# A change to a kernel

A Trainium2 kernel in raw Bass. Each change is traced through the code before it is run; then its result is given, and at the end why.

## The kernel

This version passes the check below. Parts that the changes do not touch are left out, as marked.

~~~python
from contextlib import ExitStack
import concourse.bass as bass
from concourse import mybir
F32 = mybir.dt.float32
BF16 = mybir.dt.bfloat16
I32 = mybir.dt.int32
U32 = mybir.dt.uint32
ALU = mybir.AluOpType
ACT = mybir.ActivationFunctionType
AX_X = mybir.AxisListType.X
P = 128
EPS = 1e-5
DEG_EPS = 1e-6
def build(nc, x, x_t, adj_t, w_gnn, b_gate, wg_t, b_router, w1b_t, w2_t, b2, out):
    B, _, TD = x.shape
    D = P
    T = TD // D
    N = P * T
    NE = wg_t.shape[1]
    H = w2_t.shape[1] // NE
    HC = H // P
# ... lines 22 to 37 stand in the diff
            return ctx.enter_context(nc.sbuf_tensor(name, shape, dt))
        def ps(name, shape):
            return ctx.enter_context(nc.psum_tensor(name, shape, F32))
        def sem(name):
            return ctx.enter_context(nc.semaphore(name))
# ... lines 43 to 50 left out
        before = sb("before", [P, P], BF16)
# ... lines 52 to 54 left out
        adj_sb = sb("adj_sb", [P, 2, T * N])
        x1 = sb("x1", [P, B * TD])
        x_t_sb = sb("x_t_sb", [P, 2, N])
        f_hom = sb("f_hom", [P, T, D])
        het_gate = sb("het_gate", [P, 2, T, 2 * D])
        col_sum = sb("col_sum", [P, N])
# ... lines 61 to 64 left out
        mean_var = sb("mean_var", [P, 2, T, 2])
# ... lines 66 to 75 left out
        chosen = sb("chosen", [P, K, T, NE])
        picked = sb("picked", [P, T, NE], BF16)
        place = sb("place", [P, T, NE])
# ... lines 79 to 85 stand in the diff
        def in_adj(buf, n):
            at = used[buf]
            used[buf] += n
# ... lines 89 to 114 stand in the diff
        bank = [ps(f"bank{i}", [P, 512]) for i in range(8)]
        hom_ps = bank[0:2]
# ... lines 117 to 120 left out
        rank_ps, total_ps = bank[7][:, 0:T * NE], bank[7][:, 128:128 + NE]
        s_const = sem("s_const")
# ... lines 123 to 129 stand in the diff
        stats_ready = [sem(f"stats_ready{i}") for i in range(2)]
# ... lines 131 to 137 stand in the diff
        hom_ready, hom_read = sem("hom_ready"), sem("hom_read")
        x1_ready = sem("x1_ready")
# ... lines 140 to 144 left out
        slots_ready, shift_ready, copied = sem("slots_ready"), sem("shift_ready"), sem("copied")
# ... lines 146 to 156 stand in the diff
        y_ready, y_biased, y_scaled = sem("y_ready"), sem("y_biased"), sem("y_scaled")
        returned = [sem(f"returned{i}") for i in range(R)]
        y_loaded = [sem(f"y_loaded{i}") for i in range(2)]
        out_ready = sem("out_ready")
# ... lines 161 to 239 stand in the diff
            pool.memset(ones_bf[:, :], 1.0).then_inc(pool_chain, 1)
            pool.memset(ones_f[:, :], 1.0)
            pool.memset(minus_half[:, :], -0.5)
            pool.wait_ge(pool_chain, 2)
            pool.affine_select(out=ident[:, :], in_=ident[:, :], compare_op=ALU.not_equal, fill=1.0, base=0,
                               pattern=[[-1, P]], channel_multiplier=1)
            pool.affine_select(out=before[:, :], in_=ones_bf[:, :], compare_op=ALU.is_gt, fill=0.0, base=0,
# ... lines 247 to 256 stand in the diff
            last.then_inc(pool_const, 1)
            def held():
                pool.sem_inc(pool_waits, 1)
            def rstd_of(ln, b):
                pool.sem_clear(pool_chain)
                pool.wait_ge(stats_ready[ln], b + 1)
                held()
                pool.tensor_scalar(rstd[:, ln, :], mean_var[:, ln, :, 1], EPS, None, ALU.add).then_inc(pool_chain, 1)
                pool.wait_ge(pool_chain, 1)
                pool.tensor_tensor(rstd[:, ln, :], rstd[:, ln, :], minus_half[:, :], ALU.pow
                                   ).then_inc(rstd_ready[ln], 1)
            def degree_norm(b, par):
                pool.sem_clear(pool_chain)
                pool.wait_ge(deg_read, b + 1)
                pool.tensor_tensor(norm[:, par, :], deg_sb[:, :], minus_half[:, :], ALU.pow).then_inc(pool_chain, 1)
                pool.wait_ge(pool_chain, 1)
# ... lines 273 to 275 left out
            def second_shift(b):
# ... lines 277 to 280 left out
                pool.wait_ge(pool_chain, 1)
                pool.tensor_scalar(shift[:, :], shift[:, :], -1.0, None, ALU.mult).then_inc(shift_ready, 1)
            def scatter(b, par, which, first=False):
                if first:
                    pool.wait_ge(slots_ready, b + 1)
                    held()
                for n in which:
                    k, t = n // T, n % T
# ... lines 289 to 294 stand in the diff
                if prev > 1:
                    scatter(b - 2, par, range(6, K * T))
                if nxt:
# ... lines 298 to 302 left out
                if prev:
                    scatter(b - 1, 1 - par, range(4, 6))
            rstd_of(0, 0)
            degree_norm(0, 0)
# ... lines 307 to 342 stand in the diff
        def _(pe):
# ... lines 344 to 359 left out
            def ranks(b):
# ... lines 361 to 363 left out
                for s in range(1, T):
                    pe.matmul(rank_ps[:, s * NE:], ones_bf[:, :], flat[:, 0:(T - s) * NE], start=False,
                              stop=(s == T - 1), skip_group_check=True)
                for t in range(T):
                    m = pe.matmul(total_ps, ones_bf[:, :], picked[:, t, :], start=(t == 0), stop=(t == T - 1),
# ... lines 369 to 375 stand in the diff
                    m = pe.matmul(deg_ps[:, t:t + 1], col_sum[:, t * P:(t + 1) * P], ones_f[:, 0:1],
                                  start=True, stop=True)
                m.then_inc(deg_summed, 1)
            def project(b, par, r):
                pe.wait_ge(x_loaded[par], 32 * (r + 1))
                for t in range(T):
                    if not isinstance(b, int) or b * T + t >= 2:
# ... lines 383 to 413 stand in the diff
            pe.matmul(w_sum_ps, ones_f[:, :], w_raw[:, :], start=True, stop=True).then_inc(w_summed, 1)
# ... lines 415 to 427 left out
            def tile_step(i, c):
                tau = R * i + c
                known = isinstance(tau, int)
                t = tau + 2
                if not known or t < TILES:
                    s = (c + 2) % R
                    pe.wait_ge(rt_loaded[s], 16 * (i + (c + 2) // R + 1))
                    pe.transpose(bank[c % 2][:, 0:P], rt[:, s, 0:D], ident[:, :]).then_inc(rt_turned, 1)
                t = tau - 1
                if not known or t >= 0:
                    col = pe.value_load(tab_w2[0:1, cols(t, 1)], min_val=0, max_val=(NE - 1) * H)
                    for half in range(2):
                        pe.wait_ge(h_t_ready[half], t + 1)
                    if not known or t >= 2:
                        pe.wait_ge(y_biased, t - 1)
                    for j in range(HC):
                        m = pe.matmul(bank[6 + (c + 1) % 2][:, 0:D], h_t[:, (c + 1) % 2, j * P:(j + 1) * P],
                                      w2_sb[:, cols(col + j * D, D)], start=(j == 0), stop=(j == HC - 1))
# ... lines 446 to 463 stand in the diff
                for h in range(2):
# ... lines 465 to 473 stand in the diff
                                   scale=rstd[:, 0, t:t + 1]).then_inc(proj_read, 1)
            def hom_evac(b, par, h):
                act.wait_ge(hom_ready, 2 * b + h + 1)
# ... lines 477 to 484 left out
            def second_norm(b, par, r):
# ... lines 486 to 488 left out
                for t in range(T):
                    m = act.activation(payload[:, par, 0, t, 0:D], x1[:, cols(b * TD + t * D, D)], ACT.Identity,
                                       bias=shift[:, t:t + 1], scale=rstd[:, 1, t:t + 1])
# ... lines 492 to 508 left out
            def step(b, par, r, prev=True, nxt=True):
# ... lines 510 to 513 left out
                elu_exp(b, 0)
# ... lines 515 to 525 stand in the diff
            with act.Fori(1, B // 2 - 1) as i:
# ... lines 527 to 531 left out
            def tile_step(i, c):
                tau = R * i + c
                known = isinstance(tau, int)
                t = tau - 1
                if not known or t >= 0:
                    act.wait_ge(y_biased, t + 1)
                    act.activation(y_out[:, (c - 1) % R, :], y_b[:, (c + 1) % 2, :], ACT.Copy,
                                   scale=rt[:, (c - 1) % R, D + 1:D + 2]).then_inc(y_scaled, 1)
                t = tau + 2
                if not known or t < TILES:
                    act.wait_ge(rt_turned, t + 1)
                    act.activation(rt_t[:, c % 2, :], bank[c % 2][:, 0:P], ACT.Copy).then_inc(rt_t_ready, 1)
                t = tau + 1
                if not known or 0 <= t < TILES:
                    act.wait_ge(h_ready[0], t + 1)
# ... lines 547 to 559 stand in the diff
            steps = [0]
            def fresh():
                dve.sem_clear(dve_chain)
                steps[0] = 0
            def link(ins):
                steps[0] += 1
                ins.then_inc(dve_chain, 1)
                dve.wait_ge(dve_chain, steps[0])
            def row_stats(b, par, ln, r=None):
                fresh()
                if ln == 0:
                    dve.wait_ge(x_loaded[par], 32 * (r + 1))
                else:
                    dve.wait_ge(x1_ready, 2 * (b + 1))
                dve.sem_inc(dve_waits, 1)
                for t in range(T):
                    last = dve.bn_stats(stats[:, ln, t, :], x1[:, cols(b * TD + t * D, D)])
                link(last)
# ... lines 578 to 589 stand in the diff
                dve.tensor_tensor(g, g, b_gate_sb[:, :].rearrange("p (o d) -> p o d", o=1).broadcast_to((P, T, D)),
                                  ALU.add).then_inc(gate_biased, 1)
            def degree(b):
                dve.wait_ge(deg_summed, b + 1)
                dve.tensor_scalar(deg_sb[:, :], deg_ps, DEG_EPS, None, ALU.add).then_inc(deg_read, 1)
# ... lines 595 to 614 left out
            def route(b, par):
# ... lines 616 to 642 left out
                prob = [payload[:, par, k, :, D + 1] for k in range(K)]
                link(dve.reciprocal(prob[0], p_sum[:, :]))
                dve.tensor_tensor(prob[1], p_exp[:, :], prob[0], ALU.mult)
# ... lines 646 to 670 stand in the diff
                    degree(b + 1)
# ... lines 672 to 676 left out
            dve.wait_ge(w_summed, 1)
# ... lines 678 to 684 stand in the diff
            step(2, 0, 1)
# ... lines 686 to 722 stand in the diff
                known = isinstance(tau, int)
                t = tau - 1
                if not known or t >= 0:
                    s = (c - 1) % R
                    if not known or t >= R:
                        dve.wait_ge(returned[s], 16 * (i + (c - 1) // R))
                    dve.tensor_copy(dest[:, s:s + 1], rt[:, s, D:D + 1].bitcast(I32))
                    col = dve.value_load(tab_e[0:1, cols(t, 1)], min_val=0, max_val=(NE - 1) * D)
                    dve.wait_ge(y_ready, t + 1)
                    if not known or t >= 2:
                        dve.wait_ge(y_scaled, t - 1)
                    dve.tensor_tensor(y_b[:, (c + 1) % 2, :], bank[6 + (c + 1) % 2][:, 0:D],
                                      b2_sb[:, cols(col, D)], ALU.add).then_inc(y_biased, 1)
                t = tau + 1
                if not known or 0 <= t < TILES:
                    dve.wait_ge(h_ready[1], t + 1)
                    for j in range(HC // 2):
# ... lines 740 to 756 stand in the diff
    import concourse.bacc as bacc
# ... lines 758 to 760 left out
    ne, h, _ = L0_ffn_W1.shape
    c = np.ascontiguousarray
    rows = lambda a: c(np.broadcast_to(np.asarray(a).reshape(1, -1), (P, a.size)))
# ... lines 764 to 785 left out
~~~

## The check

Each version is built for the chip and then run in the instruction-level simulator with its race detector on. The run must end, and the outputs must be finite and agree with the reference within bounds. A version can fail by a data race, a semaphore race, a deadlock, NaN or inf, wrong values, a read of memory that it has not written, or a refusal by the build. The simulator fills memory that was never written with NaN and refuses most reads of bytes that still belong to an earlier tile.

## Change 1, to the kernel above

~~~diff
--- before.py
+++ after.py
@@ -22,16 +22,23 @@
     WB = H + HC
     K = 2
     TOK = B * N
+    G = 2
+    GB = B // G
     REG = TOK + P
-    FULL = K * TOK // P
-    TILES = FULL + NE
-    SPARE = TILES - FULL
+    GROWS = NE * REG
+    FULL = K * TOK // P // G
+    GT = FULL + NE
+    TILES = G * GT
+    SPARE = GT - FULL
     ROW = D + 2
     GN = 3 * D
-    R, W = 8, 4
+    R = 8
+    TURNS = TILES // R
+    C_TURN = TURNS // G + 4
     HALF = T // 2
-    routed = nc.dram_tensor("routed", (NE * REG + SPARE * P, ROW), F32, kind="Internal").ap()
-    expert_out = nc.dram_tensor("expert_out", (K * TOK + (NE + SPARE) * P, D), F32, kind="Internal").ap()
+    QT = 4
+    routed = nc.dram_tensor("routed", (G * GROWS + SPARE * P, ROW), F32, kind="Internal").ap()
+    expert_out = nc.dram_tensor("expert_out", (K * TOK + (G * NE + SPARE) * P, D), F32, kind="Internal").ap()
     expert_out_kb = expert_out[0:K * TOK, :].rearrange("(k b p t) d -> k b p (t d)", k=K, b=B, p=P)
     with ExitStack() as ctx:
         def sb(name, shape, dt=F32):
@@ -79,7 +86,9 @@
         place_k = sb("place_k", [P, K, T, NE])
         slot_f = sb("slot_f", [P, K, T])
         slot = sb("slot", [P, 2, K, T], I32)
-        next_row = sb("next_row", [P, NE])
+        next_row = sb("next_row", [P, (B + 1) * NE])
+        group_at = sb("group_at", [P, B])
+        pad_rows = sb("pad_rows", [P, NE, ROW])
         p_exp = sb("p_exp", [P, T])
         p_sum = sb("p_sum", [P, T])
         used = [0, 0]
@@ -89,26 +98,27 @@
             assert used[buf] <= T * N
             return adj_sb[:, buf, at:at + n]
         b2_sb = in_adj(0, NE * D)
-        pad_rows = in_adj(0, NE * ROW).rearrange("p (e r) -> p e r", r=ROW)
-        spare_rows = in_adj(0, SPARE * ROW).rearrange("p (e r) -> p e r", r=ROW)
-        pad_slot = in_adj(0, NE).bitcast(I32)
         y_in = in_adj(0, 2 * K * TD).rearrange("p (s k n) -> p s k n", s=2, k=K)
-        tile_iota = in_adj(1, TILES)
         rt = in_adj(1, R * ROW).rearrange("p (s r) -> p s r", r=ROW)
-        w1 = in_adj(1, W * WB).rearrange("p (s n) -> p s n", s=W)
+        w1 = in_adj(1, R * WB).rearrange("p (s n) -> p s n", s=R)
         rt_t = in_adj(1, 2 * P).rearrange("p (s n) -> p s n", s=2)
         h_t = in_adj(1, 2 * H).rearrange("p (s n) -> p s n", s=2)
         y_b = in_adj(1, 2 * D).rearrange("p (s n) -> p s n", s=2)
         y_out = in_adj(1, R * D).rearrange("p (s n) -> p s n", s=R)
         dest = in_adj(1, R).bitcast(I32)
         part_iota = sb("part_iota", [P, 1])
+        pad_slot = sb("pad_slot", [P, G, NE], I32)
+        tile_iota = sb("tile_iota", [P, GT])
+        upto = sb("upto", [P, NE, NE])
         count_i = sb("count_i", [P, NE], I32)
         tiles_e = sb("tiles_e", [P, NE])
+        tiles_upto = sb("tiles_upto", [P, NE, NE])
         tiles_end = sb("tiles_end", [P, NE])
-        skip_e = sb("skip_e", [P, NE])
-        reach = sb("reach", [P, TILES])
-        tile_e = sb("tile_e", [P, TILES])
-        tile_row = sb("tile_row", [P, TILES])
+        row_of = sb("row_of", [P, NE + 1])
+        row_step = sb("row_step", [P, NE])
+        reach = sb("reach", [P, GT, NE])
+        tile_e = sb("tile_e", [P, GT])
+        tile_row = sb("tile_row", [P, GT])
         tab_w2 = sb("tab_w2", [P, TILES], I32)
         tab_e = sb("tab_e", [P, TILES], I32)
         tab_row = sb("tab_row", [P, TILES], I32)
@@ -123,7 +133,8 @@
         s_wexp = sem("s_wexp")
         s_bias = sem("s_bias")
         x_loaded = [sem(f"x_loaded{i}") for i in range(2)]
-        adj_loaded = [sem(f"adj_loaded{i}") for i in range(2)]
+        adj_loaded = [[sem(f"adj_loaded{i}_{q}") for q in range(QT)] for i in range(2)]
+        adj_used = sem("adj_used")
         iotas = sem("iotas")
         pool_const = sem("pool_const")
         dve_const = sem("dve_const")
@@ -131,7 +142,7 @@
         rstd_ready = [sem(f"rstd_ready{i}") for i in range(2)]
         w_summed, w_centred = sem("w_summed"), sem("w_centred")
         turned, x2n_t_ready = sem("turned"), sem("x2n_t_ready")
-        sum_ready = sem("sum_ready")
+        sum_parts = sem("sum_parts")
         deg_summed, deg_read, norm_ready = sem("deg_summed"), sem("deg_read"), sem("norm_ready")
         projected, proj_read = sem("projected"), sem("proj_read")
         gate_biased, gate_ready = sem("gate_biased"), sem("gate_ready")
@@ -146,11 +157,11 @@
         scattered = [sem(f"scattered{i}") for i in range(2)]
         dve_chain, pool_chain = sem("dve_chain"), sem("pool_chain")
         dve_waits, pool_waits = sem("dve_waits"), sem("pool_waits")
-        spares_written = sem("spares_written")
+        spares_ready, spares_written = sem("spares_ready"), sem("spares_written")
         pads_ready, pads_written = sem("pads_ready"), sem("pads_written")
         pad_slots_ready, tables_ready = sem("pad_slots_ready"), sem("tables_ready")
         rt_loaded = [sem(f"rt_loaded{i}") for i in range(R)]
-        w1_loaded = [sem(f"w1_loaded{i}") for i in range(W)]
+        w1_loaded = [sem(f"w1_loaded{i}") for i in range(R)]
         rt_turned, rt_t_ready = sem("rt_turned"), sem("rt_t_ready")
         h_ready = [sem("h_ready_act"), sem("h_ready_dve")]
         h_t_ready = [sem("h_t_ready_act"), sem("h_t_ready_dve")]
@@ -161,79 +172,112 @@
         stored = sem("stored")
         assert P == D, "a tile's table entry tab_e serves rows of w1b_t and columns of b2_sb"
         block = ctx.enter_context(nc.Block())
-        def run_tiles(eng, tile_step, first):
+        def run_tiles(eng, tile_step, first, cuts=(), between=None):
             for c in range(R + first, R):
                 tile_step(-1, c)
             tile_step(0, 0)
             for c in range(1, R + 1):
                 tile_step(0, c)
-            with eng.Fori(1, TILES // R - 1) as i:
-                for c in range(1, R + 1):
-                    tile_step(i, c)
+            ends = [1, *cuts, TURNS - 1]
+            for a, z in zip(ends, ends[1:]):
+                if a > 1:
+                    between(a)
+                with eng.Fori(a, z) as i:
+                    for c in range(1, R + 1):
+                        tile_step(i, c)
             for c in range(1, R + 1):
-                tile_step(TILES // R - 1, c)
-        QTR = T * N // 4
+                tile_step(TURNS - 1, c)
+        QTR = T * N // QT
         def cols(at, n):
             return bass.ds(at, n)
         @block.sync
         def _(sp):
-            def load(b, par, r):
+            def load_rows(b, par, r):
                 if not isinstance(b, int) or b >= 2:
-                    sp.wait_ge(hom_ready, 2 * (b - 1))
+                    sp.wait_ge(projected, T * (b - 1))
                 sp.dma_start(x1[:, cols(b * TD, TD)], x[bass.ds(b, 1), :, :].rearrange("b p n -> (b p) n")
                              ).then_inc(x_loaded[par], 16)
                 sp.dma_start(x_t_sb[:, par, :], x_t[bass.ds(b, 1), :, :].rearrange("b p n -> (b p) n")
                              ).then_inc(x_loaded[par], 16)
-                for q in range(4):
+            def load_adj(b, par):
+                for q in range(QT):
+                    if not isinstance(b, int) or b >= 2:
+                        sp.wait_ge(adj_used, QT * (b - 2) + q + 1)
                     sp.dma_start(adj_sb[:, par, q * QTR:(q + 1) * QTR],
                                  adj_t[bass.ds(b, 1), :, q * QTR:(q + 1) * QTR].rearrange("b p n -> (b p) n")
-                                 ).then_inc(adj_loaded[par], 16)
-            load(0, 0, 0)
+                                 ).then_inc(adj_loaded[par][q], 16)
+            load_rows(0, 0, 0)
             for dst, src in ((w_raw, w_gnn), (b_gate_sb, b_gate), (wg_sb, wg_t), (b_router_sb, b_router)):
                 sp.dma_start(dst[:, :], src).then_inc(s_const, 16)
-            load(1, 1, 0)
+            load_adj(0, 0)
+            load_rows(1, 1, 0)
+            load_adj(1, 1)
             sp.dma_start(w2_sb[:, :], w2_t).then_inc(s_wexp, 16)
+            sp.wait_ge(spares_ready, 1)
+            for j in range(SPARE):
+                sp.dma_start(routed[G * GROWS + j * P:G * GROWS + (j + 1) * P, :], pad_rows[:, j, :]
+                             ).then_inc(spares_written, 16)
             with sp.Fori(1, B // 2) as r:
-                load(2 * r, 0, r)
-                load(2 * r + 1, 1, r)
+                for par in range(2):
+                    load_rows(2 * r + par, par, r)
+                    load_adj(2 * r + par, par)
             sp.wait_ge(hom_ready, 2 * (B - 1))
             sp.dma_start(b2_sb, b2).then_inc(s_bias, 16)
-            sp.wait_ge(pads_ready, 1)
-            for j in range(SPARE):
-                sp.dma_start(routed[NE * REG + j * P:NE * REG + (j + 1) * P, :], spare_rows[:, j, :]
-                             ).then_inc(spares_written, 16)
-            sp.wait_ge(tables_ready, 1)
-            for par in range(2):
-                sp.wait_ge(scattered[par], 16 * K * T * B // 2)
-            sp.wait_ge(pads_written, 16 * NE)
-            sp.wait_ge(spares_written, 16 * SPARE)
-            def load_tile(t, s):
-                row = sp.value_load(tab_row[0:1, cols(t, 1)], min_val=0, max_val=NE * REG + (SPARE - 1) * P)
-                sp.dma_start(rt[:, s, :], routed[bass.ds(row, P), :]).then_inc(rt_loaded[s], 16)
-                e = sp.value_load(tab_e[0:1, cols(t, 1)], min_val=0, max_val=(NE - 1) * P)
-                if not isinstance(t, int) or t >= W:
-                    sp.wait_ge(h_t_ready[0], t - W + 1)
-                    sp.wait_ge(h_t_ready[1], t - W + 1)
-                sp.dma_start(w1[:, s % W, :], w1b_t[bass.ds(e, P), :]).then_inc(w1_loaded[s % W], 16)
-            for t in range(R):
-                load_tile(t, t)
-            with sp.Fori(1, TILES // R) as i:
+            def table(i, tab, most):
+                return nc.values_load_multi_w_load_instructions(
+                    tab[0:1, cols(R * i, R)], engines=(mybir.EngineType.SP,), min_val=0, max_val=most,
+                    skip_runtime_bounds_check_because="the table's entries lie in these bounds for any routing"
+                )[1]
+            def load_turn(i):
+                rows = table(i, tab_row, G * GROWS + (SPARE - 1) * P)
+                experts = table(i, tab_e, (NE - 1) * P)
                 for s in range(R):
-                    sp.wait_ge(y_scaled, R * (i - 1) + s + 1)
-                    load_tile(R * i + s, s)
-            for s in range(R):
-                sp.wait_ge(returned[s], 16 * (TILES // R))
+                    if not isinstance(i, int) or i >= 1:
+                        sp.wait_ge(y_scaled, R * (i - 1) + s + 1)
+                    sp.dma_start(rt[:, s, :], routed[bass.ds(rows[s], P), :]).then_inc(rt_loaded[s], 16)
+                    sp.dma_start(w1[:, s, :], w1b_t[bass.ds(experts[s], P), :]).then_inc(w1_loaded[s], 16)
+            def group_routed(g):
+                sp.wait_ge(tables_ready, g + 1)
+                for par in range(2):
+                    sp.wait_ge(scattered[par], 16 * K * T * GB // 2 * (g + 1))
+                sp.wait_ge(pads_written, 16 * NE * (g + 1))
             def load_y(b, par):
+                if not isinstance(b, int) or b >= 2:
+                    sp.wait_ge(out_ready, b - 1)
                 for k in range(K):
                     sp.dma_start(y_in[:, par, k, :],
                                  expert_out_kb[k, bass.ds(b, 1), :, :].rearrange("b p n -> (b p) n")
                                  ).then_inc(y_loaded[par], 16)
-            load_y(0, 0)
-            load_y(1, 1)
-            with sp.Fori(1, B // 2) as r:
-                for par in range(2):
-                    sp.wait_ge(out_ready, 2 * (r - 1) + par + 1)
-                    load_y(2 * r + par, par)
+            def load_y_from(b0, then=lambda b: None):
+                if b0 == 0:
+                    for b in range(2):
+                        load_y(b, b)
+                        then(b)
+                    b0 = 2
+                    turns = GB // 2 - 1
+                else:
+                    turns = GB // 2
+                with sp.Fori(0, turns) as r:
+                    for par in range(2):
+                        load_y(b0 + 2 * r + par, par)
+                        then(b0 + 2 * r + par)
+            group_routed(0)
+            sp.wait_ge(spares_written, 16 * SPARE)
+            sp.wait_ge(hom_ready, 2 * B)
+            load_turn(0)
+            with sp.Fori(1, TURNS // G) as i:
+                load_turn(i)
+            group_routed(1)
+            with sp.Fori(TURNS // G, C_TURN - 1) as i:
+                load_turn(i)
+            for s in range(R):
+                sp.wait_ge(returned[s], 16 * (TURNS // G))
+            load_y_from(0, lambda b: load_turn(C_TURN - 1 + b))
+            with sp.Fori(C_TURN - 1 + GB, TURNS) as i:
+                load_turn(i)
+            for s in range(R):
+                sp.wait_ge(returned[s], 16 * TURNS)
+            load_y_from(GB)
         @block.gpsimd
         def _(pool):
             pool.memset(ident[:, :], 0.0).then_inc(pool_chain, 1)
@@ -247,10 +291,21 @@
                                pattern=[[1, P]], channel_multiplier=-1)
             pool.iota(iota_e[:, :], pattern=[[1, NE]], base=0, channel_multiplier=0,
                       allow_small_or_imprecise_dtypes=True)
-            pool.iota(next_row[:, :], pattern=[[REG, NE]], base=0, channel_multiplier=0,
+            pool.iota(next_row[:, 0:NE], pattern=[[REG, NE]], base=0, channel_multiplier=0,
                       allow_small_or_imprecise_dtypes=True)
             pool.iota(part_iota[:, :], pattern=[[0, 1]], base=0, channel_multiplier=1,
                       allow_small_or_imprecise_dtypes=True)
+            pool.iota(tile_iota[:, :], pattern=[[1, GT]], base=0, channel_multiplier=0,
+                      allow_small_or_imprecise_dtypes=True)
+            for g in range(G):
+                pool.memset(group_at[:, g * GB:(g + 1) * GB], float(g * GROWS))
+            pool.memset(pad_rows[:, :, :], 0.0).then_inc(pool_chain, 1)
+            pool.memset(upto[:, :, :], 0.0).then_inc(pool_chain, 1)
+            pool.wait_ge(pool_chain, 4)
+            for e in range(NE):
+                pool.memset(upto[:, e, 0:e + 1], 1.0)
+            pool.iota(pad_rows[:, :, D:D + 1].bitcast(I32), pattern=[[P, NE], [0, 1]], base=K * TOK + G * NE * P,
+                      channel_multiplier=1).then_inc(spares_ready, 1)
             for par in range(2):
                 last = pool.iota(payload[:, par, :, :, D:D + 1].bitcast(I32), pattern=[[TOK, K], [1, T], [0, 1]], base=(par - 2) * N,
                                  channel_multiplier=T)
@@ -289,6 +344,20 @@
                     pool.indirect_dma_start(
                         routed[:, :], bass.IndirectOffsetOnAxis(ap=slot[:, par, k, t:t + 1], axis=0),
                         payload[:, par, k, t, :], None).then_inc(scattered[par], 16)
+            def pad_ids(g):
+                if g == 0:
+                    pool.wait_ge(spares_written, 16 * SPARE)
+                else:
+                    pool.wait_ge(pads_written, 16 * NE * g)
+                pool.iota(pad_rows[:, :, D:D + 1].bitcast(I32), pattern=[[P, NE], [0, 1]],
+                          base=K * TOK + g * NE * P, channel_multiplier=1).then_inc(pads_ready, 1)
+            def pad(g, e):
+                if e == 0:
+                    pool.wait_ge(pads_ready, g + 1)
+                    pool.wait_ge(pad_slots_ready, g + 1)
+                pool.indirect_dma_start(
+                    routed[:, :], bass.IndirectOffsetOnAxis(ap=pad_slot[:, g, e:e + 1], axis=0),
+                    pad_rows[:, e, :], None).then_inc(pads_written, 16)
             def step(b, par, prev=1, nxt=True):
                 if nxt:
                     rstd_of(0, b + 1)
@@ -307,36 +376,36 @@
             step(0, 0, prev=0)
             step(1, 1, prev=1)
             step(2, 0, prev=2)
+            pad_ids(0)
             with pool.Fori(1, B // 2 - 1) as i:
                 step(2 * i + 1, 1, prev=2)
                 step(2 * i + 2, 0, prev=2)
+            for e in range(NE):
+                pad(0, e)
             step(B - 1, 1, prev=2, nxt=False)
             scatter(B - 2, 0, range(6, K * T))
-            pool.wait_ge(hom_ready, 2 * B)
-            pool.sem_clear(pool_chain)
-            pool.memset(pad_rows, 0.0).then_inc(pool_chain, 1)
-            pool.memset(spare_rows, 0.0).then_inc(pool_chain, 1)
-            pool.wait_ge(pool_chain, 2)
-            pool.iota(pad_rows[:, :, D:D + 1].bitcast(I32), pattern=[[P, NE], [0, 1]], base=K * TOK,
-                      channel_multiplier=1)
-            pool.iota(spare_rows[:, :, D:D + 1].bitcast(I32), pattern=[[P, SPARE], [0, 1]],
-                      base=K * TOK + NE * P, channel_multiplier=1).then_inc(pads_ready, 1)
-            pool.iota(tile_iota, pattern=[[1, TILES]], base=0, channel_multiplier=0,
-                      allow_small_or_imprecise_dtypes=True).then_inc(iotas, 1)
-            scatter(B - 1, 1, range(K * T), first=True)
-            pool.wait_ge(pads_ready, 1)
-            pool.wait_ge(pad_slots_ready, 1)
-            for e in range(NE):
-                pool.indirect_dma_start(
-                    routed[:, :], bass.IndirectOffsetOnAxis(ap=pad_slot[:, e:e + 1], axis=0),
-                    pad_rows[:, e, :], None).then_inc(pads_written, 16)
             def send(t, s):
                 pool.wait_ge(y_scaled, t + 1)
                 held()
                 pool.indirect_dma_start(
                     expert_out[:, :], bass.IndirectOffsetOnAxis(ap=dest[:, s:s + 1], axis=0),
                     y_out[:, s, :], None).then_inc(returned[s], 16)
-            with pool.Fori(0, TILES // R) as i:
+            def late(n):
+                if n < K * T:
+                    scatter(B - 1, 1, range(n, n + 1), first=(n == 0))
+                else:
+                    if n == K * T:
+                        pad_ids(1)
+                    pad(1, n - K * T)
+            LATE_TURNS = 4
+            every = LATE_TURNS * R / (K * T + NE)
+            n = 0
+            for t in range(LATE_TURNS * R):
+                send(t, t % R)
+                while n < K * T + NE and n * every < t + 1:
+                    late(n)
+                    n += 1
+            with pool.Fori(LATE_TURNS, TURNS) as i:
                 for s in range(R):
                     send(R * i + s, s)
         @block.tensor
@@ -369,7 +438,7 @@
                                   skip_group_check=True)
                 m.then_inc(ranked, 1)
             def degree(b):
-                pe.wait_ge(sum_ready, b + 1)
+                pe.wait_ge(sum_parts, QT * (b + 1))
                 if not isinstance(b, int) or b >= 2:
                     pe.wait_ge(scores_ready, b - 1)
                 for t in range(T):
@@ -383,31 +452,37 @@
                         pe.wait_ge(proj_read, T * b + t - 1)
                     pe.matmul(proj_ps[t % 2][:, 0:GN], x_t_sb[:, par, t * P:(t + 1) * P], w_gnn_sb[:, :],
                               start=True, stop=True).then_inc(projected, 1)
-            def aggregate(b, par, tiles, wait=False, done=False):
-                h = tiles[0] // HALF
-                if wait:
-                    if not isinstance(b, int) or b >= 1:
+            def aggregate(b, par, h, blocks):
+                for c in blocks:
+                    if h == 0:
+                        pe.wait_ge(proj_read, T * b + c + 1)
+                    if c == 0 and (not isinstance(b, int) or b >= 1):
                         pe.wait_ge(hom_read, 2 * (b - 1) + h + 1)
-                for t in tiles:
-                    for c in range(T):
-                        if t == 0:
-                            pe.wait_ge(proj_read, T * b + c + 1)
-                        at = (c * T + t) * P
-                        m = pe.matmul(hom_ps[h][:, (t % HALF) * P:(t % HALF + 1) * P], adj_sb[:, par, at:at + P],
-                                      f_hom[:, c, :], start=(c == 0), stop=(c == T - 1))
-                if done:
-                    m.then_inc(hom_ready, 1)
+                    for j in range(HALF):
+                        at = (c * T + h * HALF + j) * P
+                        m = pe.matmul(hom_ps[h][:, j * P:(j + 1) * P], adj_sb[:, par, at:at + P],
+                                      f_hom[:, c, :], start=(c == 0 and j == 0), stop=(c == T - 1),
+                                      skip_group_check=True)
+                    if h == 1 and c % 2 == 1:
+                        m.then_inc(adj_used, 1)
+                    if c == T - 1 and h == 0:
+                        m.then_inc(hom_ready, 1)
+                    if c == T - 1 and h == 1:
+                        pe.wait_ge(adj_used, QT * (b + 1))
+                        pe.sem_inc(hom_ready, 1)
             def step(b, par, r, prev=True, nxt=True):
-                aggregate(b, par, range(0, HALF), wait=True, done=True)
+                aggregate(b, par, 0, range(T))
                 if prev:
                     turn_x2n(b - 1, 1 - par)
                     router(b - 1)
-                aggregate(b, par, range(HALF, T - 2), wait=True)
+                aggregate(b, par, 1, range(0, 4))
                 if prev:
                     ranks(b - 1)
-                aggregate(b, par, range(T - 2, T), done=True)
+                aggregate(b, par, 1, range(4, 6))
                 if nxt:
                     degree(b + 1)
+                aggregate(b, par, 1, range(6, T))
+                if nxt:
                     project(b + 1, 1 - par, r + par)
             pe.wait_ge(pool_const, 1)
             pe.wait_ge(s_const, 64)
@@ -446,18 +521,18 @@
                     m.then_inc(y_ready, 1)
                 t = tau + 1
                 if not known or 0 <= t < TILES:
-                    pe.wait_ge(w1_loaded[(c + 1) % W], 16 * (R // W * i + (c + 1) // W + 1))
+                    pe.wait_ge(w1_loaded[(c + 1) % R], 16 * (i + (c + 1) // R + 1))
                     pe.wait_ge(rt_t_ready, t + 1)
                     for half in range(2):
                         for j in range(HC // 2):
                             n = half * HC // 2 + j
                             m = pe.matmul(bank[2 + 2 * ((c + 1) % 2) + half][:, j * P:(j + 1) * P],
-                                          w1[:, (c + 1) % W, n * P:(n + 1) * P], rt_t[:, (c + 1) % 2, :],
+                                          w1[:, (c + 1) % R, n * P:(n + 1) * P], rt_t[:, (c + 1) % 2, :],
                                           start=True, stop=True)
                         m.then_inc(h_ready[half], 1)
             pe.wait_ge(tables_ready, 1)
             pe.wait_ge(s_wexp, 16)
-            run_tiles(pe, tile_step, -2)
+            run_tiles(pe, tile_step, -2, (TURNS // G,), lambda i: pe.wait_ge(tables_ready, 2))
         @block.scalar
         def _(act):
             def turned_evac(b):
@@ -465,9 +540,10 @@
                     act.wait_ge(turned, 2 * b + h + 1)
                     act.activation(x2n_t[:, h * HALF * P:(h + 1) * HALF * P], turn_ps[h][:, :], ACT.Copy
                                    ).then_inc(x2n_t_ready, 1)
-            def project_evac(b, par):
-                act.wait_ge(norm_ready, b + 1)
-                for t in range(T):
+            def project_evac(b, par, tiles):
+                if tiles[0] == 0:
+                    act.wait_ge(norm_ready, b + 1)
+                for t in tiles:
                     act.wait_ge(projected, T * b + t + 1)
                     act.activation(f_hom[:, t, :], proj_ps[t % 2][:, 0:D], ACT.Copy, scale=rstd_norm[:, t:t + 1])
                     act.activation(het_gate[:, par, t, :], proj_ps[t % 2][:, D:GN], ACT.Copy,
@@ -515,11 +591,13 @@
                 if prev:
                     prob_exp(b - 1)
                 hom_evac(b, par, 1)
+                if nxt:
+                    project_evac(b + 1, 1 - par, range(0, 3))
                 elu_exp(b, 1)
                 if nxt:
-                    project_evac(b + 1, 1 - par)
+                    project_evac(b + 1, 1 - par, range(3, T))
                 second_norm(b, par, r)
-            project_evac(0, 0)
+            project_evac(0, 0, range(T))
             step(0, 0, 0, prev=False)
             step(1, 1, 0)
             step(2, 0, 1)
@@ -547,13 +625,22 @@
                     for j in range(HC // 2):
                         m = act.activation(h_t[:, (c + 1) % 2, j * P:(j + 1) * P],
                                            bank[2 + 2 * ((c + 1) % 2)][:, j * P:(j + 1) * P], ACT.Relu,
-                                           bias=w1[:, (c + 1) % W, H + j:H + j + 1])
+                                           bias=w1[:, (c + 1) % R, H + j:H + j + 1])
                     m.then_inc(h_t_ready[0], 1)
-            run_tiles(act, tile_step, -2)
-            with act.Fori(0, B) as b:
+            def store(b):
                 act.wait_ge(out_ready, b + 1)
                 act.dma_start(out[bass.ds(b, 1), :, :].rearrange("b p n -> (b p) n"), x1[:, cols(b * TD, TD)]
                               ).then_inc(stored, 16)
+            def step_and_store(i, c):
+                tile_step(i, c)
+                if c == R // 2 and storing[0]:
+                    store(i - (C_TURN + 1))
+            storing = [False]
+            def start_storing(i):
+                storing[0] = True
+            run_tiles(act, step_and_store, -2, (C_TURN + 1,), start_storing)
+            with act.Fori(GB, B) as b:
+                store(b)
             act.wait_ge(stored, 16 * B)
         @block.vector
         def _(dve):
@@ -578,12 +665,18 @@
                 for t in range(T):
                     last = dve.bn_aggr(mean_var[:, ln, t, :], stats[:, ln, t, :])
                 last.then_inc(stats_ready[ln], 1)
-            def column_sums(b, par, r):
-                dve.wait_ge(adj_loaded[par], 64 * (r + 1))
-                if not isinstance(b, int) or b >= 1:
-                    dve.wait_ge(deg_summed, b)
-                dve.tensor_reduce(col_sum[:, :], adj_sb[:, par, :].rearrange("p (c n) -> p n c", c=T),
-                                  AX_X, ALU.add).then_inc(sum_ready, 1)
+            def column_sums(b, par, r, q):
+                a = adj_sb[:, par, :].rearrange("p (c n) -> p c n", c=T)
+                fresh()
+                dve.wait_ge(adj_loaded[par][q], 16 * (r + 1))
+                if q == 0:
+                    if not isinstance(b, int) or b >= 1:
+                        dve.wait_ge(deg_summed, b)
+                    dve.tensor_tensor(col_sum[:, :], a[:, 0, :], a[:, 1, :], ALU.add).then_inc(sum_parts, 1)
+                    return
+                dve.wait_ge(sum_parts, QT * b + q)
+                link(dve.tensor_tensor(col_sum[:, :], col_sum[:, :], a[:, 2 * q, :], ALU.add))
+                dve.tensor_tensor(col_sum[:, :], col_sum[:, :], a[:, 2 * q + 1, :], ALU.add).then_inc(sum_parts, 1)
             def gate_bias(b, par):
                 dve.wait_ge(proj_read, T * (b + 1))
                 g = het_gate[:, par, :, D:2 * D]
@@ -646,25 +739,68 @@
             def place_rows(b, par):
                 fresh()
                 dve.wait_ge(ranked, b + 1)
-                nr = next_row[:, :].rearrange("p (o e) -> p o e", o=1).broadcast_to((P, T, NE))
+                now = next_row[:, cols(b * NE, NE)]
+                nr = now.rearrange("p (o e) -> p o e", o=1).broadcast_to((P, T, NE))
                 link(dve.tensor_tensor(place[:, :, :], rank_ps.rearrange("p (t e) -> p t e", t=T), nr, ALU.add))
-                dve.tensor_tensor(next_row[:, :], next_row[:, :], total_ps, ALU.add)
+                dve.tensor_tensor(next_row[:, cols((b + 1) * NE, NE)], now, total_ps, ALU.add)
                 pl = place[:, :, :].rearrange("p (o t) e -> p o t e", o=1).broadcast_to((P, K, T, NE))
                 link(dve.tensor_tensor(place_k[:, :, :, :], chosen[:, :, :, :], pl, ALU.mult))
                 link(dve.tensor_reduce(slot_f[:, :, :], place_k[:, :, :, :], AX_X, ALU.add))
                 dve.wait_ge(copied, b + 1)
-                dve.tensor_copy(slot[:, par, :, :], slot_f[:, :, :]).then_inc(slots_ready, 1)
+                dve.tensor_scalar(slot[:, par, :, :], slot_f[:, :, :], group_at[:, cols(b, 1)], None, ALU.add
+                                  ).then_inc(slots_ready, 1)
             route_r = [None]
+            def tile_table(g):
+                first, end = next_row[:, g * GB * NE:][:, 0:NE], next_row[:, (g + 1) * GB * NE:][:, 0:NE]
+                at = group_at[:, g * GB:g * GB + 1]
+                dve.wait_ge(slots_ready, (g + 1) * GB)
+                fresh()
+                dve.scalar_tensor_tensor(pad_slot[:, g, :], end, at, part_iota[:, 0:1].broadcast_to((P, NE)),
+                                         ALU.add, ALU.add).then_inc(pad_slots_ready, 1)
+                link(dve.tensor_tensor(tiles_e[:, :], end, first, ALU.subtract))
+                link(dve.tensor_scalar(count_i[:, :], tiles_e[:, :], float(P - 1), None, ALU.add))
+                link(dve.tensor_scalar(count_i[:, :], count_i[:, :], 7, None, ALU.logical_shift_right))
+                link(dve.tensor_copy(tiles_e[:, :], count_i[:, :]))
+                link(dve.tensor_tensor(tiles_upto[:, :, :], upto[:, :, :],
+                                       tiles_e[:, :].rearrange("p (o f) -> p o f", o=1).broadcast_to((P, NE, NE)),
+                                       ALU.mult))
+                link(dve.tensor_reduce(tiles_end[:, :], tiles_upto[:, :, :], AX_X, ALU.add))
+                link(dve.tensor_tensor(tiles_e[:, :], tiles_e[:, :], tiles_end[:, :], ALU.subtract))
+                link(dve.scalar_tensor_tensor(row_of[:, 0:NE], tiles_e[:, :], float(P), first, ALU.mult, ALU.add))
+                dve.tensor_scalar(row_of[:, NE:NE + 1], tiles_end[:, NE - 1:NE], -float(P), float(G * GROWS),
+                                  ALU.mult, ALU.add)
+                link(dve.tensor_scalar(row_of[:, 0:NE], row_of[:, 0:NE], at, None, ALU.add))
+                link(dve.tensor_tensor(row_step[:, :], row_of[:, 1:NE + 1], row_of[:, 0:NE], ALU.subtract))
+                wide = (P, GT, NE)
+                link(dve.tensor_tensor(reach[:, :, :], tile_iota[:, :].rearrange("p (t o) -> p t o", o=1).broadcast_to(wide),
+                                       tiles_end[:, :].rearrange("p (o e) -> p o e", o=1).broadcast_to(wide), ALU.is_ge))
+                dve.tensor_reduce(tile_e[:, :], reach[:, :, :], AX_X, ALU.add)
+                link(dve.tensor_tensor(reach[:, :, :], reach[:, :, :],
+                                       row_step[:, :].rearrange("p (o e) -> p o e", o=1).broadcast_to(wide), ALU.mult))
+                link(dve.tensor_reduce(tile_row[:, :], reach[:, :, :], AX_X, ALU.add))
+                link(dve.scalar_tensor_tensor(tile_row[:, :], tile_iota[:, :], float(P), tile_row[:, :],
+                                              ALU.mult, ALU.add))
+                mine = slice(g * GT, (g + 1) * GT)
+                dve.tensor_scalar(tab_w2[:, mine], tile_e[:, :], float(NE - 1), float(H), ALU.min, ALU.mult)
+                dve.tensor_scalar(tab_e[:, mine], tile_e[:, :], float(NE - 1), float(P), ALU.min, ALU.mult)
+                dve.tensor_scalar(tab_row[:, mine], tile_row[:, :], row_of[:, 0:1], None, ALU.add
+                                  ).then_inc(tables_ready, 1)
             def step(b, par, r, prev=True, nxt=True):
-                gate_bias(b, par)
+                def sums(q):
+                    if nxt:
+                        column_sums(b + 1, 1 - par, r + par, q)
                 if nxt:
                     row_stats(b + 1, 1 - par, 0, r + par)
-                    column_sums(b + 1, 1 - par, r + par)
+                gate_bias(b, par)
+                sums(0)
                 combine(b, par, 0)
+                sums(1)
                 if prev:
                     route_r[0] = r - 1 + par
                     route(b - 1, 1 - par)
                 residual(b, 0)
+                sums(2)
+                sums(3)
                 if prev:
                     place_rows(b - 1, 1 - par)
                 if nxt:
@@ -678,7 +814,8 @@
             dve.scalar_tensor_tensor(w_gnn_sb[:, :], w_sum_ps, -1.0 / D, w_raw[:, :], ALU.mult, ALU.add
                                      ).then_inc(w_centred, 1)
             row_stats(0, 0, 0, 0)
-            column_sums(0, 0, 0)
+            for q in range(QT):
+                column_sums(0, 0, 0, q)
             degree(0)
             step(0, 0, 0, prev=False)
             step(1, 1, 0)
@@ -686,37 +823,10 @@
             with dve.Fori(1, B // 2 - 1) as i:
                 step(2 * i + 1, 1, i)
                 step(2 * i + 2, 0, i + 1)
+            tile_table(0)
             step(B - 1, 1, B // 2 - 1, nxt=False)
             route(B - 1, 1)
             place_rows(B - 1, 1)
-            dve.wait_ge(slots_ready, B)
-            dve.wait_ge(iotas, 1)
-            dve.tensor_scalar(pad_slot, next_row[:, :], part_iota[:, 0:1], None, ALU.add).then_inc(pad_slots_ready, 1)
-            fresh()
-            for e in range(NE):
-                last = dve.tensor_scalar(count_i[:, e:e + 1], next_row[:, e:e + 1], float(P - 1 - e * REG), None,
-                                         ALU.add)
-            link(last)
-            link(dve.tensor_scalar(count_i[:, :], count_i[:, :], 7, None, ALU.logical_shift_right))
-            link(dve.tensor_copy(tiles_e[:, :], count_i[:, :]))
-            link(dve.tensor_copy(tiles_end[:, 0:1], tiles_e[:, 0:1]))
-            for e in range(1, NE):
-                link(dve.tensor_tensor(tiles_end[:, e:e + 1], tiles_end[:, e - 1:e], tiles_e[:, e:e + 1], ALU.add))
-            link(dve.tensor_scalar(skip_e[:, :], tiles_e[:, :], -float(P), float(REG), ALU.mult, ALU.add))
-            dve.tensor_scalar(tile_e[:, :], tile_iota, tiles_end[:, 0:1], None, ALU.is_ge)
-            link(dve.tensor_scalar(tile_row[:, :], tile_iota, float(P), None, ALU.mult))
-            for e in range(NE):
-                if e:
-                    dve.scalar_tensor_tensor(tile_e[:, :], tile_iota, tiles_end[:, e:e + 1], tile_e[:, :],
-                                             ALU.is_ge, ALU.add)
-                link(dve.tensor_scalar(reach[:, :], tile_iota, tiles_end[:, e:e + 1], skip_e[:, e:e + 1],
-                                       ALU.is_ge, ALU.mult))
-                link(dve.tensor_tensor(tile_row[:, :], tile_row[:, :], reach[:, :], ALU.add))
-            link(dve.tensor_scalar(tile_e[:, :], tile_e[:, :], float(NE - 1), None, ALU.min))
-            dve.tensor_scalar(tab_w2[:, :], tile_e[:, :], float(H), None, ALU.mult)
-            dve.tensor_scalar(tab_e[:, :], tile_e[:, :], float(P), None, ALU.mult)
-            dve.tensor_copy(tab_row[:, :], tile_row[:, :]).then_inc(tables_ready, 1)
-            dve.wait_ge(tables_ready, 1)
             dve.wait_ge(s_bias, 16)
             def tile_step(i, c):
                 tau = R * i + c
@@ -740,17 +850,37 @@
                         n = HC // 2 + j
                         m = dve.tensor_scalar(h_t[:, (c + 1) % 2, n * P:(n + 1) * P],
                                               bank[3 + 2 * ((c + 1) % 2)][:, j * P:(j + 1) * P],
-                                              w1[:, (c + 1) % W, H + n:H + n + 1], 0.0, ALU.add, ALU.max)
+                                              w1[:, (c + 1) % R, H + n:H + n + 1], 0.0, ALU.add, ALU.max)
                     m.then_inc(h_t_ready[1], 1)
-            run_tiles(dve, tile_step, -1)
-            with dve.Fori(0, B // 2) as r:
+            def add_rows(b, par, r, part, parts):
+                n = TD // parts
+                fresh()
+                dve.wait_ge(y_loaded[par], 16 * K * (r + 1))
+                at = slice(part * n, (part + 1) * n)
+                xb = x1[:, cols(b * TD + part * n, n)]
+                link(dve.tensor_tensor(y_in[:, par, 0, at], y_in[:, par, 0, at], y_in[:, par, 1, at], ALU.add))
+                last = dve.tensor_tensor(xb, xb, y_in[:, par, 0, at], ALU.add)
+                if part == parts - 1:
+                    last.then_inc(out_ready, 1)
+            tile_step(-1, R - 1)
+            tile_step(0, 0)
+            tile_table(1)
+            for c in range(1, R + 1):
+                tile_step(0, c)
+            with dve.Fori(1, C_TURN) as i:
+                for c in range(1, R + 1):
+                    tile_step(i, c)
+            with dve.Fori(0, GB // 2) as r:
                 for par in range(2):
-                    b = 2 * r + par
-                    fresh()
-                    dve.wait_ge(y_loaded[par], 16 * K * (r + 1))
-                    xb = x1[:, cols(b * TD, TD)]
-                    link(dve.tensor_tensor(y_in[:, par, 0, :], y_in[:, par, 0, :], y_in[:, par, 1, :], ALU.add))
-                    dve.tensor_tensor(xb, xb, y_in[:, par, 0, :], ALU.add).then_inc(out_ready, 1)
+                    for c in range(1, R + 1):
+                        tile_step(C_TURN + 2 * r + par, c)
+                        if c % 2 == 0:
+                            add_rows(2 * r + par, par, r, c // 2 - 1, R // 2)
+            for c in range(1, R + 1):
+                tile_step(TURNS - 1, c)
+            with dve.Fori(GB // 2, B // 2) as r:
+                for par in range(2):
+                    add_rows(2 * r + par, par, r, 0, 1)
 def kernel(x, adj, L0_gnn_W_t, L0_gnn_b_t, L0_gnn_W_h, L0_gnn_theta, L0_ffn_Wg, L0_ffn_bg, L0_ffn_W1, L0_ffn_b1,
            L0_ffn_W2, L0_ffn_b2):
     import numpy as np
~~~

### Trace

1. Hunks in order.
 - Sizes: G=2 groups. GB, GROWS, FULL, GT, TILES, TURNS and C_TURN are redefined, and `routed` and `expert_out` grow.
 - SBUF: `next_row` holds B+1 snapshots. `group_at`, `upto`, `row_of` and `row_step` are new. `w1` has R slots in adj buffer 1; `pad_rows`, `pad_slot` and `tile_iota` leave the adj buffers.
 - Semaphores: `adj_loaded` per quarter, `adj_used`, `sum_parts`, `spares_ready`, and R of `w1_loaded`.
 - SP: split loads, `load_turn`, `group_routed`, and `load_y_from` interleaved with tile loads.
 - Pool: early constants, two pad rounds, and the last batch's scatters among sends.
 - PE: aggregation block by block, with a cut in `run_tiles`.
 - ACT: split `project_evac`, and stores inside the tile turns.
 - DVE: column sums by quarter, `tile_table(g)`, and `add_rows` inside the tile turns.

2. Numbers. Eight column blocks (four quarters of two) give T=8, HALF=4. DVE runs turn 0, turns 1..C_TURN-1, GB turns from C_TURN, then TURNS-1, so full coverage needs TURNS-1 = C_TURN+GB. With FULL=16·GB this gives GB+NE/8=5. NE=8 and B=8 fit, with GB=4. So GT=72, TILES=144, TURNS=18, C_TURN=13, and 13+4=17 agrees. The steps below use these values.

3. Is an adjacency quarter overwritten early? `load_adj(b)` waits for `adj_used` at `QT * (b - 2) + q + 1`. For b=2, q=0 that is 1, reached when h=1, c=1 of batch 0 completes. The h=0 reads of the same blocks are earlier on PE, and the Trainium skill's TensorE page has matmuls completing in program order. The DVE reads precede PE's `wait_ge(sum_parts, QT * (b + 1))`. For b=7, q=3 the wait is 24, the last quarter of batch 5. Closed.

4. PSUM flags in `aggregate`. Each hom bank now opens with `start=(c == 0 and j == 0)`. For j=1..3 at c=0 the bits of their own columns are clear, so they overwrite; for c≥1 they add. The PSUM page gives exactly this idiom for groups with disjoint columns. Correct here. `hom_ready` is raised to 2b+2 by `sem_inc` only after `wait_ge(adj_used, QT * (b + 1))`, hence after completion.

5. Does the split `project_evac` overwrite `f_hom` early? It follows `hom_evac(b, par, 1)`, whose wait is 2b+2, so every aggregate read of batch b is finished. `col_sum` at q=0 waits for `deg_summed` at b, and later quarters wait for `sum_parts` at QT*b+q and link their first addition. Both are ordered.

6. `load_rows(b)` waits for `projected` at T*(b-1), so `x_t_sb[:, par]` has been read. DVE's own `x_loaded` wait precedes its column sums, which PE's degree and projection need, so the new increments cannot satisfy an old wait.

7. Early Pool constants: `pool_chain` goes 1, 2, then 3 (`pad_rows`) and 4 (`upto`), and `wait_ge(pool_chain, 4)` covers both before the partial writes. The spare stores read `pad_rows` after `spares_ready`. `pad_ids(0)` waits for 16*8=128 of `spares_written`, and `pad_ids(1)` for 128 of `pads_written`. No id is replaced under a DMA.

8. Tables. For two experts with 3 and 2 tiles, `tiles_end` is 3, 5 and `tiles_e` becomes 0, -3. `row_of` is then first+at minus the exclusive prefix times 128. Tile 3 reaches one end and gets 384 + row_of[0] + row_step[0] = expert 1's first row. Tiles past the total land in the spares, at most (SPARE-1)*P in. DVE's removed wait on `tables_ready`: linked instructions of `step(7)` follow table 0. For table 1, tile 73's h needs SP past `tables_ready` 2 before DVE reads tab_e[72].

9. Buffer 1: if H=512, `rt` 1040 + `w1` 4128 + 256 + 1024 + 256 + 1024 + 8 = 7736, within 8192. H is not printed. The new and resized SBUF tensors add about 6.7 KB per partition, and the whole sum cannot be formed.

10. Do both groups' spare tiles write the same `expert_out` rows unordered? Group 1's send needs `y_scaled`, behind DVE's `returned[s]` waits for earlier turns, which cover group 0's spare sends. The `returned` wait of 16*9=144 before `load_y` likewise counts only group 0's nine sends per slot. Turn 9's send on a slot needs DVE past 144 first.

11. Can SP and DVE block each other in the merged part? SP loads turns 0..8, then `Fori(TURNS // G, C_TURN - 1)` loads 9, 10, 11. After the `returned` waits, `load_y_from(0, lambda b: load_turn(C_TURN - 1 + b))` gives: load_y(0), turn 12; load_y(1), turn 13; then load_y(2), turn 14. `load_y(2)` begins with `sp.wait_ge(out_ready, b - 1)`, so `out_ready` ≥ 1 is needed before turn 14 is loaded.

12. Who raises `out_ready` to 1? Only `add_rows` with `part == parts - 1`, that is c=8 of DVE's turn 13 (r=0, par=0). The code there is `tile_step(C_TURN + 2 * r + par, c)` first, then `add_rows`. In `tile_step(13, 8)`, tau=8*13+8=112 and t=tau+1=113; `i` is symbolic, so the branch is taken with `dve.wait_ge(h_ready[1], t + 1)`, i.e. 114. Already c=7 asks for tile 112.

13. Can tile 113 be computed without turn 14? It is turn 14, slot 1. PE at i=13, c=8 waits for `w1_loaded[(c + 1) % R]`, slot 1, at `16 * (i + (c + 1) // R + 1)` = 16*(13+1+1)=240, fifteen loads of slot 1. SP has issued turns 0..13, fourteen loads, so the value is 224. The fifteenth is `load_turn(14)`, behind SP's `out_ready` wait.

14. Is there another source? `w1_loaded` is incremented only in `load_turn`, and `out_ready` only in `add_rows`; earlier parts (c=2, 4, 6) do not increment. The cycle is: SP waits on DVE's out_ready 1, DVE on PE, PE on SP's turn-14 load. It does not depend on timing, and for any GB above 2 the same offset holds: finishing turn C_TURN needs turn C_TURN+1, loaded only with b=2.

15. Weighing: accesses before this point close in the printed lines, apart from the unprinted H and waits in omitted helpers. The cycle of steps 11 to 14 is certain on every schedule. The forecast is that the run will stop in turn 13 with `out_ready` at 0: a deadlock.

Verdict before the run: it deadlocks (chance of passing: 4 in 100).

### Result

The version failed with a data race.

~~~text
RaceCondition: Single-core race (core 0)
WRITE(mean_var) without proper synchronization with prior op READ(mean_var) which is Pool instruction #31, but this WRITE is only synchronized with Pool instructions through #30.
Prior Instruction I-1380 :  PL TensorScalarPtr out=[dt.float32@rstd_set:[[16, 128], [1, 8]]] in=[dt.float32@mean_var_set+1:[[32, 128], [2, 8]], 0.00001] op0=AluOpType.add reverse0=False op1=AluOpType.bypass reverse1=False apply_transpose=False is_tensor_scalar_addr=False is_scalar_tensor_tensor=False is_tensor_tensor_scan=False negate_second_output=False  update:S[pool_chain]++1
Current Instruction I-5621 : DVE BNStatsAggregate wait:S[dve_chain]>=1 out=[dt.float32@mean_var_set:[[32, 128], [1, 2]]] in=[dt.float32@stats_set:[[96, 128], [1, 6]]] 
~~~

## Trying a fix

The message sets DVE's first `bn_aggr` of `row_stats(1, 1, 0, 0)`, the WRITE at offset 0 of `mean_var`, against Pool's READ in `rstd_of(0, 0)`, Pool #31; DVE is synchronized only through Pool #30. Change 1 put `row_stats` before `gate_bias`. The `proj_read` wait at `T * (b + 1)` in `gate_bias` had followed ACT's `project_evac(b)`, hence Pool's norm and rstd. Pool's rewrite of `rstd[:, 0, :]` for b+1 lost the same cover against ACT's `scale=rstd[:, 0, t:t + 1]`. A wait on `rstd_ready` would cure only `mean_var`; restoring the order cures both. Steps 11 to 14 also hold: `load_y(2)` waits for `out_ready` 1 ahead of turn 14's load, so each turn must be loaded before its `load_y`.

~~~diff
--- before.py
+++ after.py
@@ -252,6 +252,6 @@
                 if b0 == 0:
                     for b in range(2):
+                        then(b)
                         load_y(b, b)
-                        then(b)
                     b0 = 2
                     turns = GB // 2 - 1
@@ -260,6 +260,6 @@
                 with sp.Fori(0, turns) as r:
                     for par in range(2):
+                        then(b0 + 2 * r + par)
                         load_y(b0 + 2 * r + par, par)
-                        then(b0 + 2 * r + par)
             group_routed(0)
             sp.wait_ge(spares_written, 16 * SPARE)
@@ -790,7 +790,7 @@
                     if nxt:
                         column_sums(b + 1, 1 - par, r + par, q)
+                gate_bias(b, par)
                 if nxt:
                     row_stats(b + 1, 1 - par, 0, r + par)
-                gate_bias(b, par)
                 sums(0)
                 combine(b, par, 0)
~~~

`gate_bias(b)` again waits for all of `project_evac(b)` before the next statistics, and nothing in that evacuation needs them, so no cycle arises. With turn 14 loaded first, DVE finishes turn 13 and raises `out_ready` to 1; its `add_rows` for batch 0 already has its rows. With turn 15 loaded first, DVE's turn 14 likewise needs only batch 1's rows. The build passed with this SBUF total. A further race hidden behind the first, in helpers left out, is the main risk. Chance of passing: 66 in 100.

The patched version failed with a data race.

~~~text
RaceCondition: Single-core race (core 0)
WRITE(reach) without proper synchronization with prior op READ(reach) which is DVE instruction #576, but this WRITE is only synchronized with DVE instructions through #575.
Prior Instruction I-6512 : DVE TensorReduce wait:S[dve_chain]>=11 out=[dt.float32@tile_e_set:[[72, 128], [1, 72]]] in=[dt.float32@reach_set:[[576, 128], [8, 72], [1, 8]]] op=AluOpType.add axis=AxisListType.X 
Current Instruction I-6513 : DVE TensorTensor out=[dt.float32@reach_set:[[576, 128], [1, 576]]] in=[dt.float32@reach_set:[[576, 128], [1, 576]], dt.float32@row_step_set:[[8, 128], [0, 72], [1, 8]]] op=AluOpType.mult  update:S[dve_chain]++1
~~~

### A second try, on top of the first

The `mean_var` race is gone; the run now reaches a second fault that it hid. In `tile_table`, I-6512 reduces `reach` into `tile_e` and has no `link`; I-6513, the next DVE instruction, multiplies `reach` in place by `row_step`. The WRITE is synchronized through DVE instruction #575, the READ is #576, and the wait at `dve_chain` 11 sits before the read. Change 1 added both lines: formerly `reach` was rewritten only after a linked read. The repair can put a wait between the two, and a `link` on the reduce supplies it without a second buffer. At the other unlinked lines of `tile_table` the slip does not recur: `pad_slot` and the last column of `row_of` are written apart from their neighbours, and the three table writes overwrite nothing read by an unlinked line.

~~~diff
--- before.py
+++ after.py
@@ -775,5 +775,5 @@
                 link(dve.tensor_tensor(reach[:, :, :], tile_iota[:, :].rearrange("p (t o) -> p t o", o=1).broadcast_to(wide),
                                        tiles_end[:, :].rearrange("p (o e) -> p o e", o=1).broadcast_to(wide), ALU.is_ge))
-                dve.tensor_reduce(tile_e[:, :], reach[:, :, :], AX_X, ALU.add)
+                link(dve.tensor_reduce(tile_e[:, :], reach[:, :, :], AX_X, ALU.add))
                 link(dve.tensor_tensor(reach[:, :, :], reach[:, :, :],
                                        row_step[:, :].rearrange("p (o e) -> p o e", o=1).broadcast_to(wide), ALU.mult))
~~~

The reduce now raises `dve_chain` and DVE waits for that count before it rewrites `reach`; `steps` counts the extra link, and `fresh` clears both at the next use, so later waits keep their values. The same helper serves table 1. No new semaphore or space is used. The tile phase, with the merged loads, stores and `add_rows`, has not yet been reached by the detector and carries the remaining risk. Chance of passing: 72 in 100.

The patched version passed the check.

The run of the second try confirms the `link`: the check passes, and the last patch cures the `reach` fault that the check reported. Whether a chip would get `reach` wrong without the link was not run. The patched version was not run on a chip. No run tested the swap of `then` and `load_y` alone. "each turn must be loaded before its `load_y`" is too wide: only turn 14 before `load_y(2)` and turn 15 before `load_y(3)` are forced. The restored order gives up the early `row_stats`; waits in `rstd_of` and `row_stats` could keep it.

## Why change 1 failed

A cross-engine overwrite must be ordered after the prior read. The Trainium skill's architecture page says that engines run in parallel and synchronize only through semaphores. Before the change, the `proj_read` wait protected `mean_var`; a chip could take the next batch's variance. How often is not run.

The run of the first try adds a same-engine case: for DVE's two instructions on `reach`, the check requires the rewrite to come behind a wait or an explicit drain that covers the earlier read. A linked read gave `reach` that wait before.

The trace in hindsight. No step visited the reordering in DVE's `step`, where change 1 puts `row_stats(b + 1, 1 - par, 0, r + par)` before `gate_bias(b, par)`. Step 1's DVE line leaves the move out. Step 6 looks at the start of `row_stats` but asks only about `x_loaded`, and step 15 then claims that earlier accesses "close in the printed lines". Listing the waits that used to precede `row_stats` would have shown `proj_read` gone, with `stats_ready` running only from DVE to Pool and nothing returning for `mean_var[:, 0]` before `row_stats(1, 1, 0, 0)`.

Step 8 follows the values of the tables but not the links between their instructions, so the unlinked reader of `reach` went unseen.

The cycle in steps 11 to 14 recounts correctly: 240 is needed on slot 1 and 224 is available. No run reached it, because a race stopped the check earlier and the first patch already mended it. The patched version does not have it: `then` issues turn 14 before `load_y(2)` waits on `out_ready`. The ranking failed because a certain later hang was set above unexamined earlier races.

To carry over. When a change moves a block ahead of a neighbour on the same engine, list the waits that the neighbour held and check each single-buffered tensor that the block overwrites, here `mean_var`, for a remaining wait on its reader on another engine. For a rewrite, here of `reach`, check also that a wait before it covers each earlier reader on the same engine: the reader's own link, or that of a later instruction on that engine.
